# A change to a kernel

A Trainium2 kernel in raw Bass. Each change is traced through the code before it is run; then its result is given, and at the end why.

## The inputs

From the reference program:

~~~python
kernel_name = 'mk_decoder_postln_d1_seqx_r8_4365b9'
~~~

The reference program's inputs, by name, type and shape:

~~~text
x: float32 [8, 128, 128]
ctx_1024: float32 [8, 77, 128]
L0_attn_w_qkv: float32 [128, 3072]
L0_attn_w_conv: float32 [16, 1, 13, 1]
L0_attn_w_fc: float32 [1024, 128]
L0_attn_b_fc: float32 [128]
L0_ffn_gate_w: float32 [128, 8]
L0_ffn_w1: float32 [8, 128, 512]
L0_ffn_b1: float32 [8, 512]
L0_ffn_w2: float32 [8, 512, 128]
L0_ffn_b2: float32 [8, 128]
~~~

## The kernel

This version passes the check below. Parts that the changes do not touch are left out, as marked.

~~~python
from contextlib import ExitStack
import concourse.bass as bass
from concourse import mybir
F32 = mybir.dt.float32
ALU = mybir.AluOpType
ACT = mybir.ActivationFunctionType
AX_X = mybir.AxisListType.X
P = 128
B, N, D = 8, 128, 128
H, DH = 16, 64
M = 32
L = N // M
ITERS = 6
K = 13
S = 77
E, F = 8, 512
FK = F // P
PAIRS = H // 2
HG = H // 4
GROUPS = B * HG
CH = 4
GC = GROUPS // CH
EPS = 1e-5
BANK = 512
def cubic_factors():
    r = 4.0
    for _ in range(60):
        r -= (((r - 7) * r + 15) * r - 13) / ((3 * r - 14) * r + 15)
    return r, r - 7, 13 / r
ROOT, QB, QA = cubic_factors()
def program(nc, x, ctx_in, w_qkv, w_conv, w_fc, b_fc, gate_w, w1, b1, w2, b2, out):
    ctx = ExitStack()
    with ctx:
        def sb(name, shape):
            return ctx.enter_context(nc.sbuf_tensor(name, shape, F32))
        def sem(name):
            return ctx.enter_context(nc.semaphore(name))
        bank = [ctx.enter_context(nc.psum_tensor(f"bank{i}", [P, BANK], F32)) for i in range(8)]
        ident = sb("ident", [P, P])
        eye_a = sb("eye_a", [P, M])
        ones = sb("ones", [1, P])
# ... lines 42 to 45 left out
        WT = sb("WT", [P, 3, PAIRS, D])
        wfc = sb("wfc", [P, PAIRS, D])
        NV = sb("NV", [P, H, D])
        qkl = sb("qkl", [P, PAIRS, 2, B * M])
        GG = sb("GG", [P, B, 2, H, M])
# ... lines 51 to 53 left out
        YT = sb("YT", [P, 2, BANK])
        A2 = sb("A2", [P, GROUPS, M])
        A2T = sb("A2T", [P, GROUPS, M])
        V = sb("V", [P, GROUPS, 2, M])
        MM = sb("MM", [P, GROUPS, 2, M])
        GB = sb("GB", [P, GROUPS, M])
# ... lines 60 to 65 left out
        xb = sb("xb", [P, B, D])
        gw = sb("gw", [P, E])
        w1s = sb("w1s", [P, E, F])
        b1n = sb("b1n", [E * FK, P])
        b1T = sb("b1T", [P, E * FK])
        b2s = sb("b2s", [E, D])
        st = sb("st", [P, 1024])
        prio = sb("prio", [P, E])
        gg_flat = GG[:].rearrange("p b w h m -> p (b w h m)")
        CC = gg_flat[:, 0:4096].rearrange("p (b h m) -> p b h m", b=B, h=H)
        U = gg_flat[:, 4096:8192].rearrange("p (b g d) -> p b g d", b=B, g=HG)
        CT = A1[:].rearrange("p b h m -> p (b h m)").rearrange("p (b g n) -> p b g n", b=B, g=HG)
        xTr = GB[:].rearrange("p g m -> p (g m)").rearrange("p (b n) -> p b n", b=B)
        R = E3
        v_flat = V[:].rearrange("p g w m -> p (g w m)")
        gx = v_flat[0:S, 0:1024].rearrange("p (b n) -> p b n", b=B)
        cwT = v_flat[0:E, 1024:2048]
        w2s = E3[:].rearrange("p b g n -> p (b g n)").rearrange("p (e k d) -> p e k d", e=E, k=FK)
        y = wqkv[:, 0:1024].rearrange("p (b d) -> p b d", b=B)
        x1 = wqkv[:, 1024:2048].rearrange("p (b d) -> p b d", b=B)
        xTn = wqkv[:, 2048:3072]
        x2 = xb
        acc = MM[:].rearrange("p g w m -> p (g w m)")[:, 0:1024].rearrange("p (b d) -> p b d", b=B)
        fin = MM[:].rearrange("p g w m -> p (g w m)")[:, 1024:2048].rearrange("p (b d) -> p b d", b=B)
        hT = [qkl[:].rearrange("p a w c -> p (a w c)").rearrange("p (k t) -> p k t", k=FK),
              gg_flat[:, 0:4096].rearrange("p (k t) -> p k t", k=FK)]
        Pd = qkl[:].rearrange("p a w c -> p (a w c)").rearrange("p (g c) -> p g c", g=GROUPS)
        Qd = WT[:].rearrange("p w a d -> p (w a d)").rearrange("p (s g c) -> p s g c", s=3, g=GC)
        in_x, in_wq, in_wk, in_wv = sem("in_x"), sem("in_wq"), sem("in_wk"), sem("in_wv")
        in_wfc, in_ctx, in_taps, in_bfc = sem("in_wfc"), sem("in_ctx"), sem("in_taps"), sem("in_bfc")
        in_ffn, in_b1, taps_out, in_T = sem("in_ffn"), sem("in_b1"), sem("taps_out"), sem("in_T")
        out_done = sem("out_done")
# ... lines 98 to 121 left out
        PV_mm, MQ_ready, QM_mm, V_ready = sem("PV_mm"), sem("MQ_ready"), sem("QM_mm"), sem("V_ready")
        U_mm, U_even, U_odd = sem("U_mm"), sem("U_even"), sem("U_odd")
        Pd_zero, Qd_zero = sem("Pd_zero"), sem("Qd_zero")
        attn_mm, var_ready, std_ready, x1_ready = sem("attn_mm"), sem("var_ready"), sem("std_ready"), sem("x1_ready")
        x1T_mm, x1T_ready, cs_mm, gx_ready, xa_mm = (sem("x1T_mm"), sem("x1T_ready"), sem("cs_mm"), sem("gx_ready"),
                                                     sem("xa_mm"))
        x2_ready, x2T_mm, x2T_ready = sem("x2_ready"), sem("x2T_mm"), sem("x2T_ready")
        gate_mm, gate_shift, gate_exp, cw_ready = sem("gate_mm"), sem("gate_shift"), sem("gate_exp"), sem("cw_ready")
        cwT_mm, cwT_ready, b2_mm = sem("cwT_mm"), sem("cwT_ready"), sem("b2_mm")
        up_mm, h_ready, down_mm, acc_done, fin_ready = (sem("up_mm"), sem("h_ready"), sem("down_mm"),
                                                        sem("acc_done"), sem("fin_ready"))
        padded = nc.dram_tensor("padded_taps", (H, 2 * P - 1), F32)
        toeplitz = bass.AP(padded, 0, [[1, P], [2 * P - 1, H], [1, N]])
        cols = {}
        at = 0
        for name, n in (("mx2", GROUPS), ("rs2", GROUPS), ("cs", GROUPS), ("rows", GROUPS), ("peak", 2), ("pk", 2),
                        ("prod", 1), ("cinv", 1), ("c", 1), ("mx1", B * H), ("rs1", B * H), ("nm3", B * HG),
                        ("s3", B * HG), ("r3", B * HG), ("bn", 6 * B), ("mv", 2 * B), ("sd", B), ("rstd", B),
                        ("gmx", B), ("grs", B), ("gp", B * E), ("gpm", B), ("gsm", B), ("cw", B * E),
                        ("gm", B * E)):
            cols[name] = (at, n)
            at += n
        def stat(name, lo=0, n=None):
            a, k = cols[name]
            return st[:, a + lo:a + lo + (k if n is None else n)]
        steps = ITERS * CH
        def v_count(k):
            return 5 * (k + 1) if k < steps - CH else 5 * (steps - CH) + k + 1 - (steps - CH)
        def quad(q):
            return slice(M * q, M * (q + 1))
        block = ctx.enter_context(nc.Block())
        @block.sync
        def _(sp):
            sp.dma_start(x_sb[:], x.rearrange("b n d -> n b d")).then_inc(in_x, 16)
            sp.dma_start(wqkv[:, 0:1024], w_qkv[:, 0:1024]).then_inc(in_wq, 16)
            sp.dma_start(wqkv[:, 1024:2048], w_qkv[:, 1024:2048]).then_inc(in_wk, 16)
            sp.dma_start(wqkv[:, 2048:3072], w_qkv[:, 2048:3072]).then_inc(in_wv, 16)
            sp.dma_start(taps[:], w_conv.rearrange("h a k b -> h (a k b)")).then_inc(in_taps, 16)
            sp.dma_start(wfc[:], w_fc.rearrange("(p c) d -> c p d", c=P)).then_inc(in_wfc, 16)
            sp.dma_start(ctxn[:], ctx_in.rearrange("b s d -> s b d")).then_inc(in_ctx, 16)
            sp.dma_start(bfc[:], b_fc.rearrange("(a d) -> a d", a=1).broadcast_to([P, D])).then_inc(in_bfc, 16)
            sp.dma_start(b1n[:], b1.rearrange("e (k p) -> (e k) p", k=FK)).then_inc(in_b1, 16)
            sp.wait_ge(taps_ready, 1)
            sp.dma_start(padded.ap(), tapr[:]).then_inc(taps_out, 16)
            sp.wait_ge(taps_out, 16)
            sp.dma_start(Tt[:], toeplitz).then_inc(in_T, 16)
            sp.dma_start(gw[:], gate_w).then_inc(in_ffn, 16)
            sp.dma_start(b2s[:], b2).then_inc(in_ffn, 16)
            sp.dma_start(w1s[:], w1.rearrange("e d f -> d e f")).then_inc(in_ffn, 16)
            sp.wait_ge(U_mm, B)
            sp.dma_start(w2s, w2.rearrange("e (k p) d -> p e k d", k=FK)).then_inc(in_ffn, 16)
            sp.wait_ge(fin_ready, B)
            sp.dma_start(out.rearrange("b n d -> n b d"), fin).then_inc(out_done, 16)
            sp.wait_ge(out_done, 16)
        @block.gpsimd
        def _(pool):
            nc.gpsimd.memset(ident[:], 0.0).then_inc(zero_done, 1)
            pool.wait_ge(zero_done, 1)
            nc.gpsimd.affine_select(out=ident[:], in_=ident[:], compare_op=ALU.not_equal, fill=1.0, base=0,
                                    pattern=[[-1, P]], channel_multiplier=1).then_inc(ident_ready, 1)
            nc.gpsimd.memset(tapr[:], 0.0).then_inc(taps_zero, 1)
            nc.gpsimd.memset(ones[:], 1.0).then_inc(const_ready, 1)
            for e in range(E):
                nc.gpsimd.memset(prio[:, e:e + 1], float(E - e)).then_inc(const_ready, 1)
            pool.wait_ge(taps_zero, 1)
            pool.wait_ge(in_taps, 16)
            first = P - 1 - K // 2
            nc.gpsimd.tensor_copy(tapr[:, first:first + K], taps[:, ::-1]).then_inc(taps_rev, 1)
            pool.wait_ge(taps_rev, 1)
            nc.gpsimd.tensor_scalar(tapr[:, P - 1:P], tapr[:, P - 1:P], 1.0, None, ALU.add).then_inc(taps_ready, 1)
            pool.wait_ge(ident_ready, 1)
            for q in range(4):
                eye = ident[quad(q), quad(q)]
                nc.gpsimd.tensor_scalar(eye_a[quad(q), :], eye, QA, None, ALU.mult).then_inc(const_ready, 1)
            pool.wait_ge(const_ready, 1 + E + 4)
            pool.wait_ge(xT_ready, 2)
            nc.gpsimd.tensor_copy(xTr, xT[:].rearrange("p (b n) -> p b n", b=B)[:, :, ::-1]).then_inc(xTr_ready, 1)
            pool.wait_ge(in_bfc, 16)
            nc.gpsimd.tensor_tensor(xb[:], x_sb[:], bfc[:].unsqueeze(1).broadcast_to([P, B, D]), ALU.add
                                    ).then_inc(xb_ready, 1)
            pool.wait_ge(GG_mm, H)
            nc.gpsimd.memset(Pd, 0.0).then_inc(Pd_zero, 1)
            pool.wait_ge(NV_mm, 2)
            nc.gpsimd.memset(Qd, 0.0).then_inc(Qd_zero, 1)
            for b in range(B):
                pool.wait_ge(rsum3, b + 1)
                nc.gpsimd.tensor_tensor(E3[:, b], E3[:, b], stat("r3", HG * b, HG).unsqueeze(2)
                                        .broadcast_to([P, HG, N]), ALU.mult).then_inc(attn3_ready, 1)
                pool.wait_ge(rsum1, b + 1)
                nc.gpsimd.tensor_tensor(A1[:, b], A1[:, b], stat("rs1", H * b, H).unsqueeze(2)
                                        .broadcast_to([P, H, M]), ALU.mult).then_inc(A1_ready, 1)
        @block.tensor
        def _(pe):
            mm, tr = nc.tensor.matmul, nc.tensor.transpose
            pe.wait_ge(ident_ready, 1)
            pe.wait_ge(in_x, 16)
            for b in range(B):
                i = tr(bank[b // 4][:, P * (b % 4):P * (b % 4 + 1)], x_sb[:, b, :], ident[:])
# ... lines 220 to 348 left out
            for k in range(steps + 2):
                if k < steps:
                    c = k % CH
                    if k >= CH:
                        pe.wait_ge(V_ready, 5 * (k - CH + 1))
                    if k >= 2:
                        pe.wait_ge(MQ_ready, 5 * (k - 1))
# ... lines 356 to 359 left out
                if k >= 2:
# ... lines 361 to 363 left out
                    if j >= 2:
                        pe.wait_ge(V_ready, v_count(j - 2))
                    for g in range(GC):
                        i = mm(bank[2 + c % 2][:, 64 * g + M * last:64 * g + 64], Qd[:, j % 3, g, :],
                               MM[:, GC * c + g, 1 if last else 0:2, :], start=True, stop=True)
                    i.then_inc(QM_mm, 1)
            for b in range(B):
                if b % 2 == 0:
                    pe.wait_ge(V_ready, v_count(steps - CH + b // 2))
                if b >= 4:
                    pe.wait_ge(U_even if b % 2 == 0 else U_odd, (b - 4) // 2 + 1)
                for g in range(HG):
                    for q in range(4):
                        i = mm(bank[4 + b % 4][quad(q), D * g:D * g + D], V[quad(q), HG * b + g, 1, :], R[quad(q), b, g, :],
                               start=True, stop=True)
                i.then_inc(U_mm, 1)
            for b in range(B):
                pe.wait_ge(U_even if b % 2 == 0 else U_odd, b // 2 + 1)
                for g in range(HG):
                    i = mm(bank[b // 4][:, D * (b % 4):D * (b % 4) + D], CT[:, b, g, :], U[:, b, g, :],
                           start=(g == 0), stop=(g == HG - 1))
# ... lines 385 to 403 left out
            for b in range(B):
                pe.wait_ge(x2_ready, b + 1)
                i = tr(bank[b // 4][:, N * (b % 4):N * (b % 4) + N], x2[:, b, :], ident[:])
                if b % 4 == 3:
                    i.then_inc(x2T_mm, 1)
            pe.wait_ge(in_ffn, 64)
            for b in range(B):
                pe.wait_ge(x2T_ready, b // 4 + 1)
                i = mm(bank[2][:, E * b:E * b + E], xTn[:, N * b:N * b + N], gw[:], start=True, stop=True)
            i.then_inc(gate_mm, 1)
            def up(e):
                for k in range(FK):
                    for t in range(2):
                        n = (e * FK + k) * 2 + t
                        if n >= 4:
                            pe.wait_ge(h_ready, n - 3)
                        mm(bank[n % 4][:], w1s[:, e, P * k:P * k + P], xTn[:, 512 * t:512 * t + 512],
                           start=True, stop=True).then_inc(up_mm, 1)
            def down(e):
                for b in range(B):
                    n = e * 2 + b // 4
                    if b % 4 == 0 and n >= 4:
                        pe.wait_ge(acc_done, 8 + 4 * (n - 3))
                    if b == 0:
                        pe.wait_ge(h_ready, 8 * e + 8)
                    for k in range(FK):
                        i = mm(bank[4 + n % 4][:, D * (b % 4):D * (b % 4) + D], hT[e % 2][:, k, N * b:N * b + N],
                               w2s[:, e, k, :], start=(k == 0), stop=(k == FK - 1))
                    if b % 4 == 3:
                        i.then_inc(down_mm, 1)
            pe.wait_ge(gate_shift, 1)
            up(0)
            pe.wait_ge(cw_ready, 1)
            for b in range(B):
                i = tr(bank[6 + b // 4][0:E, N * (b % 4):N * (b % 4) + N], stat("cw", E * b, E), ident[:])
                if b % 4 == 3:
                    i.then_inc(cwT_mm, 1)
            for b in range(B):
                pe.wait_ge(cwT_ready, b // 4 + 1)
                i = mm(bank[4 + b // 4][:, D * (b % 4):D * (b % 4) + D], cwT[:, N * b:N * b + N], b2s[:],
                       start=True, stop=True)
                if b % 4 == 3:
                    i.then_inc(b2_mm, 1)
            up(1)
            pe.wait_ge(acc_done, 8)
            for e in range(E):
                down(e)
                if e + 2 < E:
                    up(e + 2)
        @block.scalar
        def _(act):
            n_ac = 0
            for p in range(1, PAIRS, 2):
                act.wait_ge(qkl_mm, p + 1)
                nc.scalar.copy(qkl[:, p], bank[(2 + p) % 8][:].rearrange("p (w c) -> p w c", w=2)).then_inc(qkl_odd, 1)
            for n in range(6):
                act.wait_ge(WT_mm, n + 1)
                nc.scalar.copy(WT[:, n // 2, 4 * (n % 2):4 * (n % 2) + 4, :],
                               bank[(4 + n) % 8][:].rearrange("p (a d) -> p a d", a=4)).then_inc(WT_ready, 1)
                if n in (1, 3):
                    i = n // 2
                    act.wait_ge(sim2_shift, i + 1)
                    nc.scalar.activation(A2[:, 16 * i:16 * i + 16], A2[:, 16 * i:16 * i + 16], ACT.Exp,
                                         scale=DH ** -0.5 / L / L).then_inc(sim2_exp, 1)
            for h in range(0, H, 2):
                act.wait_ge(GG_mm, h + 1)
                nc.scalar.copy(GG[:, :, :, h, :].rearrange("p b w m -> p w b m"),
                bank[(2 + h) % 8][:].rearrange("p (w b m) -> p w b m", w=2, b=B)).then_inc(GG_even, 1)
            for n in range(2):
                act.wait_ge(NV_mm, n + 1)
                for w in range(2):
                    i = nc.scalar.copy(NV[:, 8 * n + w:8 * n + 8:2, :],
                                       bank[(5 + n + 2 * w) % 8][:].rearrange("p (a d) -> p a d", a=4))
                    i.then_inc(NV_ready if w else ac, 1)
            for n in range(2):
                act.wait_ge(ctxT_mm, n + 1)
# ... lines 480 to 496 left out
            for s in range(B + 4):
                if s < B:
                    act.wait_ge(sim1_shift, s + 1)
                    nc.scalar.activation(A1[:, s], A1[:, s], ACT.Exp, scale=DH ** -0.5 / L).then_inc(exp1_done, 1)
                    act.wait_ge(max3_ready, s + 1)
                    for g in range(HG):
                        nc.scalar.activation(E3[:, s, g, :], bank[5 + s % 2][:, N * g:N * g + N], ACT.Exp,
                                             bias=stat("nm3", HG * s + g, 1), scale=DH ** -0.5 / L,
                                             accum_out=stat("s3", HG * s + g, 1)).then_inc(exp3_done, 1)
                if 3 <= s < B + 3:
                    act.wait_ge(YT_mm, s - 2)
                    nc.scalar.copy(YT[:, (s - 3) % 2, :], bank[0][:]).then_inc(YT_ready, 1)
                if s >= 4:
                    b = s - 4
                    act.wait_ge(R_mm, b + 1)
                    nc.scalar.copy(R[:, b], bank[3 + b % 2][:].rearrange("p (g d) -> p g d", g=HG)).then_inc(R_ready, 1)
            for p in range(1, PAIRS, 2):
                act.wait_ge(C_mm, p + 1)
                nc.scalar.copy(CC[:, :, 2 * p:2 * p + 2].rearrange("p b h m -> p h b m"), bank[p][:].rearrange("p (h b m) -> p h b m", h=2, b=B)
                               ).then_inc(C_odd, 1)
            for b in range(1, B, 2):
                act.wait_ge(CT_mm, b + 1)
                nc.scalar.copy(CT[:, b], bank[b][:].rearrange("p (g n) -> p g n", g=HG)).then_inc(CT_odd, 1)
            for k in range(steps):
                c, last = k % CH, k >= steps - CH
                act.wait_ge(QM_mm, k + 1)
                nc.scalar.mul(V[:, GC * c:GC * c + GC, last:2, :],
                              bank[2 + c % 2][:].rearrange("p (g w m) -> p g w m", g=GC, w=2)[:, :, last:2, :],
                              0.25).then_inc(V_ready, 1)
                if not last:
                    for q in range(4):
                        nc.scalar.mul(Pd[quad(q), GC * c:GC * c + GC, quad(q)],
                                      bank[2 + c % 2][quad(q), :].rearrange("p (g w m) -> p g w m", g=GC, w=2)[:, :, 0, :],
                                      0.25).then_inc(V_ready, 1)
            for b in range(1, B, 2):
                act.wait_ge(U_mm, b + 1)
                nc.scalar.copy(U[:, b], bank[4 + b % 4][:].rearrange("p (g d) -> p g d", g=HG)).then_inc(U_odd, 1)
            act.wait_ge(var_ready, 1)
            nc.scalar.activation(stat("sd"), stat("sd"), ACT.Sqrt).then_inc(std_ready, 1)
            for n in range(2):
                act.wait_ge(cs_mm, n + 1)
                nc.scalar.activation(gx[:, 4 * n:4 * n + 4, :], bank[2 + n][0:S, :].rearrange("p (b n) -> p b n", b=4),
                                     ACT.Gelu_apprx_tanh).then_inc(gx_ready, 1)
            act.wait_ge(var_ready, 2)
            nc.scalar.activation(stat("sd"), stat("sd"), ACT.Sqrt).then_inc(std_ready, 1)
            act.wait_ge(gate_shift, 1)
            nc.scalar.activation(stat("gp"), stat("gp"), ACT.Exp).then_inc(gate_exp, 1)
            for n in range(E * FK * 2):
                e, k, t = n // 8, n // 2 % FK, n % 2
                act.wait_ge(up_mm, n + 1)
                if e >= 2 and n % 8 == 0:
                    act.wait_ge(down_mm, 2 * (e - 1))
                nc.scalar.activation(hT[e % 2][:, k, 512 * t:512 * t + 512], bank[n % 4][:], ACT.Gelu,
                                     bias=b1T[:, e * FK + k:e * FK + k + 1]).then_inc(h_ready, 1)
            act.wait_ge(var_ready, 3)
            nc.scalar.activation(stat("sd"), stat("sd"), ACT.Sqrt).then_inc(std_ready, 1)
        @block.vector
        def _(dve):
            v = nc.vector
            count = [0]
            def step(ins):
                ins.then_inc(ve, 1)
                count[0] += 1
            def settle():
                dve.wait_ge(ve, count[0])
            for i in range(2):
                dve.wait_ge(xT_mm, i + 1)
                v.tensor_copy(xT[:, BANK * i:BANK * (i + 1)], bank[i][:]).then_inc(xT_ready, 1)
            dve.wait_ge(xT_ready, 2)
            v.tensor_reduce(xl[:], xT[:].rearrange("p (c l) -> p c l", l=L), AX_X, ALU.add).then_inc(xl_ready, 1)
            for p in range(0, PAIRS, 2):
                dve.wait_ge(qkl_mm, p + 1)
                v.tensor_copy(qkl[:, p], bank[(2 + p) % 8][:].rearrange("p (w c) -> p w c", w=2)).then_inc(qkl_even, 1)
            for i in range(2):
                g = slice(16 * i, 16 * i + 16)
# ... lines 572 to 667 left out
            def layer_norm(n, src, dst, ready):
                settle()
                for b in range(B):
                    step(v.bn_stats(stat("bn", 6 * b, 6), src[:, b, :]))
                settle()
                for b in range(B):
                    step(v.bn_aggr(stat("mv", 2 * b, 2), stat("bn", 6 * b, 6)))
                settle()
                v.tensor_scalar(stat("sd"), stat("mv").rearrange("p (b w) -> p b w", w=2)[:, :, 1], EPS, None,
                                ALU.add).then_inc(var_ready, 1)
                dve.wait_ge(std_ready, n + 1)
                step(v.reciprocal(stat("rstd"), stat("sd")))
                settle()
                for b in range(B):
                    v.tensor_scalar(dst[:, b, :], src[:, b, :], stat("mv", 2 * b, 1), stat("rstd", b, 1),
                                    ALU.subtract, ALU.mult).then_inc(ready, 1)
# ... lines 684 to 708 left out
            settle()
            v.tensor_tensor(gp, gl, stat("gmx").unsqueeze(2).broadcast_to(be), ALU.subtract).then_inc(gate_shift, 1)
            dve.wait_ge(gate_exp, 1)
            step(v.tensor_reduce(stat("grs"), gp, AX_X, ALU.add))
# ... lines 713 to 717 left out
            step(v.tensor_reduce(stat("gpm"), gp, AX_X, ALU.max))
            settle()
            step(v.tensor_tensor(gm, gp, stat("gpm").unsqueeze(2).broadcast_to(be), ALU.is_equal))
            settle()
            step(v.tensor_tensor(gm, gm, prio[:].unsqueeze(1).broadcast_to(be), ALU.mult))
            settle()
            step(v.tensor_reduce(stat("gsm"), gm, AX_X, ALU.max))
            settle()
            step(v.tensor_tensor(gm, gm, stat("gsm").unsqueeze(2).broadcast_to(be), ALU.is_equal))
            settle()
            v.tensor_tensor(cw, gm, stat("gpm").unsqueeze(2).broadcast_to(be), ALU.mult).then_inc(cw_ready, 1)
            for n in range(2):
                dve.wait_ge(cwT_mm, n + 1)
                v.tensor_copy(cwT[:, BANK * n:BANK * n + BANK], bank[6 + n][0:E, :]).then_inc(cwT_ready, 1)
            dve.wait_ge(x2_ready, B)
            dve.wait_ge(cw_ready, 1)
            for n in range(2):
                dve.wait_ge(b2_mm, n + 1)
                v.tensor_tensor(acc[:, 4 * n:4 * n + 4, :], x2[:, 4 * n:4 * n + 4, :],
                                bank[4 + n][:].rearrange("p (b d) -> p b d", b=4), ALU.add).then_inc(acc_done, 4)
            for e in range(E):
                for b in range(B):
                    if b % 4 == 0:
                        dve.wait_ge(down_mm, 2 * e + b // 4 + 1)
                    dve.wait_ge(acc_done, 8 * (e + 1) - 7 + b if e else 8)
                    v.scalar_tensor_tensor(out=acc[:, b, :], in0=bank[4 + (2 * e + b // 4) % 4][:, D * (b % 4):D * (b % 4) + D],
                                           scalar=stat("cw", E * b + e, 1), in1=acc[:, b, :],
                                           op0=ALU.mult, op1=ALU.add).then_inc(acc_done, 1)
            dve.wait_ge(acc_done, 8 * (E + 1))
            layer_norm(2, acc, fin, fin_ready)
INS = ["x", "ctx_1024", "L0_attn_w_qkv", "L0_attn_w_conv", "L0_attn_w_fc", "L0_attn_b_fc", "L0_ffn_gate_w",
       "L0_ffn_w1", "L0_ffn_b1", "L0_ffn_w2", "L0_ffn_b2"]
def kernel(**inputs):
    import numpy as np
    import concourse.bacc as bacc
# ... lines 753 to 755 left out
    for name in INS:
        a = np.ascontiguousarray(inputs[name])
        arrays["in_" + name] = a
        args.append(nc.dram_tensor("in_" + name, a.shape, mybir.dt.from_np(a.dtype), kind="ExternalInput").ap())
    args.append(nc.dram_tensor("out_x", (B, N, D), F32, kind="ExternalOutput").ap())
# ... lines 761 to 764 left out
~~~

## The check

Each version is built for the chip and then run in the instruction-level simulator with its race detector on. The run must end, and the outputs must be finite and agree with the reference within bounds. A version can fail by a data race, a semaphore race, a deadlock, NaN or inf, wrong values, a read of memory that it has not written, or a refusal by the build. The simulator fills memory that was never written with NaN and refuses most reads of bytes that still belong to an earlier tile. The race detector takes semaphore waits and drains, with what follows from them, as order. Queue order serves between TensorE's matmuls and transposes, except in the row-tile case below; on another engine it does not order a compute instruction's write after an earlier compute instruction's read, whatever the distance. It also counts as data races, when nothing orders them, two engines on one PSUM bank and 32-partition quadrant, reads included; two matmuls from different row tiles of one tiling mode into one bank and quadrant; and two Pool instructions in which different Q7 cores both read or both write the same 16 partitions, the cores being counted from each operand's start partition. A wait on an engine's compute instruction covers its earlier compute instructions. Most reads of SBUF or PSUM bytes last written under another tensor's name are refused, padding included.

## Change 1, to the kernel above

~~~diff
--- before.py
+++ after.py
@@ -2,6 +2,7 @@
 import concourse.bass as bass
 from concourse import mybir
 F32 = mybir.dt.float32
+U32 = mybir.dt.uint32
 ALU = mybir.AluOpType
 ACT = mybir.ActivationFunctionType
 AX_X = mybir.AxisListType.X
@@ -20,6 +21,7 @@
 GROUPS = B * HG
 CH = 4
 GC = GROUPS // CH
+NB = B * N // P + E - 1
 EPS = 1e-5
 BANK = 512
 def cubic_factors():
@@ -31,8 +33,8 @@
 def program(nc, x, ctx_in, w_qkv, w_conv, w_fc, b_fc, gate_w, w1, b1, w2, b2, out):
     ctx = ExitStack()
     with ctx:
-        def sb(name, shape):
-            return ctx.enter_context(nc.sbuf_tensor(name, shape, F32))
+        def sb(name, shape, dtype=F32):
+            return ctx.enter_context(nc.sbuf_tensor(name, shape, dtype))
         def sem(name):
             return ctx.enter_context(nc.semaphore(name))
         bank = [ctx.enter_context(nc.psum_tensor(f"bank{i}", [P, BANK], F32)) for i in range(8)]
@@ -69,9 +71,17 @@
         b1n = sb("b1n", [E * FK, P])
         b1T = sb("b1T", [P, E * FK])
         b2s = sb("b2s", [E, D])
-        st = sb("st", [P, 1024])
+        st = sb("st", [P, 1152])
         prio = sb("prio", [P, E])
+        before = sb("before", [P, P])
+        ones_pp = sb("ones_pp", [P, P])
+        full_at = sb("full_at", [P, 8])
+        upto = sb("upto", [P, E, E])
+        block_no = sb("block_no", [1, NB])
+        slot_u = sb("slot_u", [P, B], U32)
+        expert_u = sb("expert_u", [1, NB], U32)
         gg_flat = GG[:].rearrange("p b w h m -> p (b w h m)")
+        b1T3 = b1T[:].rearrange("p (e k) -> p e k", e=E)
         CC = gg_flat[:, 0:4096].rearrange("p (b h m) -> p b h m", b=B, h=H)
         U = gg_flat[:, 4096:8192].rearrange("p (b g d) -> p b g d", b=B, g=HG)
         CT = A1[:].rearrange("p b h m -> p (b h m)").rearrange("p (b g n) -> p b g n", b=B, g=HG)
@@ -87,8 +97,13 @@
         x2 = xb
         acc = MM[:].rearrange("p g w m -> p (g w m)")[:, 0:1024].rearrange("p (b d) -> p b d", b=B)
         fin = MM[:].rearrange("p g w m -> p (g w m)")[:, 1024:2048].rearrange("p (b d) -> p b d", b=B)
-        hT = [qkl[:].rearrange("p a w c -> p (a w c)").rearrange("p (k t) -> p k t", k=FK),
-              gg_flat[:, 0:4096].rearrange("p (k t) -> p k t", k=FK)]
+        qk_flat = qkl[:].rearrange("p a w c -> p (a w c)")
+        xs = WT[:].rearrange("p w a d -> p (w a d)")[:, 0:NB * D].rearrange("p (j d) -> p j d", j=NB)
+        xsT = qk_flat[:, 0:NB * P].rearrange("p (j t) -> p j t", j=NB)
+        ys = qk_flat[:, NB * P:2 * NB * P].rearrange("p (j d) -> p j d", j=NB)
+        hn = gg_flat[:, 0:3 * F].rearrange("p (s f) -> p s f", s=3)
+        hT = gg_flat[:, 2048:2048 + 3 * F].rearrange("p (s c) -> p s c", s=3)
+        yg = gg_flat[:, 4096:5120].rearrange("p (b d) -> p b d", b=B)
         Pd = qkl[:].rearrange("p a w c -> p (a w c)").rearrange("p (g c) -> p g c", g=GROUPS)
         Qd = WT[:].rearrange("p w a d -> p (w a d)").rearrange("p (s g c) -> p s g c", s=3, g=GC)
         in_x, in_wq, in_wk, in_wv = sem("in_x"), sem("in_wq"), sem("in_wk"), sem("in_wv")
@@ -128,9 +143,20 @@
         x2_ready, x2T_mm, x2T_ready = sem("x2_ready"), sem("x2T_mm"), sem("x2T_ready")
         gate_mm, gate_shift, gate_exp, cw_ready = sem("gate_mm"), sem("gate_shift"), sem("gate_exp"), sem("cw_ready")
         cwT_mm, cwT_ready, b2_mm = sem("cwT_mm"), sem("cwT_ready"), sem("b2_mm")
-        up_mm, h_ready, down_mm, acc_done, fin_ready = (sem("up_mm"), sem("h_ready"), sem("down_mm"),
-                                                        sem("acc_done"), sem("fin_ready"))
+        route_const, sel_ready, nsel_ready, rank_mm = (sem("route_const"), sem("sel_ready"), sem("nsel_ready"),
+                                                       sem("rank_mm"))
+        slot_ready, expert_ready = sem("slot_ready"), sem("expert_ready")
+        xs_zero, xs_cleared, xs_sent = sem("xs_zero"), sem("xs_cleared"), sem("xs_sent")
+        xs_loaded = [sem(f"xs_loaded{n}") for n in range(3)]
+        xsT_mm, xsT_ready = sem("xsT_mm"), sem("xsT_ready")
+        up_mm, hn_ready, hn_mm, h_ready, down_mm, ys_ready = (sem("up_mm"), sem("hn_ready"), sem("hn_mm"),
+                                                              sem("h_ready"), sem("down_mm"), sem("ys_ready"))
+        yg_loaded = [sem(f"yg_loaded{b}") for b in range(B)]
+        ys_sent, base_ready, acc_ready, fin_ready = (sem("ys_sent"), sem("base_ready"),
+                                                                sem("acc_ready"), sem("fin_ready"))
         padded = nc.dram_tensor("padded_taps", (H, 2 * P - 1), F32)
+        xs_dram = nc.dram_tensor("sorted_tokens", (NB * P, D), F32)
+        ys_dram = nc.dram_tensor("sorted_outputs", (NB * P, D), F32)
         toeplitz = bass.AP(padded, 0, [[1, P], [2 * P - 1, H], [1, N]])
         cols = {}
         at = 0
@@ -138,7 +164,8 @@
                         ("prod", 1), ("cinv", 1), ("c", 1), ("mx1", B * H), ("rs1", B * H), ("nm3", B * HG),
                         ("s3", B * HG), ("r3", B * HG), ("bn", 6 * B), ("mv", 2 * B), ("sd", B), ("rstd", B),
                         ("gmx", B), ("grs", B), ("gp", B * E), ("gpm", B), ("gsm", B), ("cw", B * E),
-                        ("gm", B * E)):
+                        ("gm", B * E), ("nsel", E), ("cmp", E * 8), ("nb", E), ("cum", E), ("start", E),
+                        ("slots", B * E), ("slot", B), ("bcmp", NB * E), ("bexp", NB)):
             cols[name] = (at, n)
             at += n
         def stat(name, lo=0, n=None):
@@ -146,7 +173,9 @@
             return st[:, a + lo:a + lo + (k if n is None else n)]
         steps = ITERS * CH
         def v_count(k):
-            return 5 * (k + 1) if k < steps - CH else 5 * (steps - CH) + k + 1 - (steps - CH)
+            return 5 * (k + 1) if k < steps - CH else 5 * (steps - CH) + 4 * (k + 1 - (steps - CH))
+        def slot_rows(t):
+            return t.ap().rearrange("(j p) d -> p j d", p=P)
         def quad(q):
             return slice(M * q, M * (q + 1))
         block = ctx.enter_context(nc.Block())
@@ -170,6 +199,15 @@
             sp.dma_start(w1s[:], w1.rearrange("e d f -> d e f")).then_inc(in_ffn, 16)
             sp.wait_ge(U_mm, B)
             sp.dma_start(w2s, w2.rearrange("e (k p) d -> p e k d", k=FK)).then_inc(in_ffn, 16)
+            sp.wait_ge(xs_zero, 1)
+            sp.dma_start(slot_rows(xs_dram), xs).then_inc(xs_cleared, 16)
+            sp.wait_ge(xs_sent, 16 * B)
+            for n in range(3):
+                js = slice(5 * n, 5 * n + 5)
+                sp.dma_start(xs[:, js, :], slot_rows(xs_dram)[:, js, :]).then_inc(xs_loaded[n], 16)
+            for j in range(NB):
+                sp.wait_ge(ys_ready, j + 1)
+                sp.dma_start(slot_rows(ys_dram)[:, j, :], ys[:, j, :]).then_inc(ys_sent, 16)
             sp.wait_ge(fin_ready, B)
             sp.dma_start(out.rearrange("b n d -> n b d"), fin).then_inc(out_done, 16)
             sp.wait_ge(out_done, 16)
@@ -183,6 +221,18 @@
             nc.gpsimd.memset(ones[:], 1.0).then_inc(const_ready, 1)
             for e in range(E):
                 nc.gpsimd.memset(prio[:, e:e + 1], float(E - e)).then_inc(const_ready, 1)
+            nc.gpsimd.memset(before[:], 1.0).then_inc(route_const, 1)
+            nc.gpsimd.memset(ones_pp[:], 1.0).then_inc(route_const, 1)
+            nc.gpsimd.memset(upto[:], 0.0).then_inc(route_const, 1)
+            for k in range(8):
+                nc.gpsimd.memset(full_at[:, k:k + 1], float(P * k)).then_inc(route_const, 1)
+            for j in range(NB):
+                nc.gpsimd.memset(block_no[:, j:j + 1], float(j)).then_inc(route_const, 1)
+            pool.wait_ge(route_const, 3 + 8 + NB)
+            nc.gpsimd.affine_select(out=before[:], in_=before[:], compare_op=ALU.is_gt, fill=0.0, base=0,
+                                    pattern=[[1, P]], channel_multiplier=-1).then_inc(route_const, 1)
+            for e in range(E):
+                nc.gpsimd.memset(upto[:, e, 0:e + 1], 1.0).then_inc(route_const, 1)
             pool.wait_ge(taps_zero, 1)
             pool.wait_ge(in_taps, 16)
             first = P - 1 - K // 2
@@ -210,6 +260,19 @@
                 pool.wait_ge(rsum1, b + 1)
                 nc.gpsimd.tensor_tensor(A1[:, b], A1[:, b], stat("rs1", H * b, H).unsqueeze(2)
                                         .broadcast_to([P, H, M]), ALU.mult).then_inc(A1_ready, 1)
+            pool.wait_ge(QM_mm, steps)
+            nc.gpsimd.memset(xs, 0.0).then_inc(xs_zero, 1)
+            pool.wait_ge(x2_ready, B)
+            pool.wait_ge(xs_cleared, 16)
+            pool.wait_ge(slot_ready, 1)
+            for b in range(B):
+                nc.gpsimd.indirect_dma_start(out=xs_dram.ap(), out_offset=bass.IndirectOffsetOnAxis(slot_u[:, b:b + 1], 0),
+                                             in_=x2[:, b, :], in_offset=None).then_inc(xs_sent, 16)
+            pool.wait_ge(ys_sent, 16 * NB)
+            for b in range(B):
+                nc.gpsimd.indirect_dma_start(out=yg[:, b, :], out_offset=None, in_=ys_dram.ap(),
+                                             in_offset=bass.IndirectOffsetOnAxis(slot_u[:, b:b + 1], 0)
+                                             ).then_inc(yg_loaded[b], 16)
         @block.tensor
         def _(pe):
             mm, tr = nc.tensor.matmul, nc.tensor.transpose
@@ -373,9 +436,8 @@
                 if b >= 4:
                     pe.wait_ge(U_even if b % 2 == 0 else U_odd, (b - 4) // 2 + 1)
                 for g in range(HG):
-                    for q in range(4):
-                        i = mm(bank[4 + b % 4][quad(q), D * g:D * g + D], V[quad(q), HG * b + g, 1, :], R[quad(q), b, g, :],
-                               start=True, stop=True)
+                    i = mm(bank[4 + b % 4][:, D * g:D * g + D], Pd[:, HG * b + g, :], R[:, b, g, :],
+                           start=True, stop=True)
                 i.then_inc(U_mm, 1)
             for b in range(B):
                 pe.wait_ge(U_even if b % 2 == 0 else U_odd, b // 2 + 1)
@@ -411,28 +473,15 @@
                 pe.wait_ge(x2T_ready, b // 4 + 1)
                 i = mm(bank[2][:, E * b:E * b + E], xTn[:, N * b:N * b + N], gw[:], start=True, stop=True)
             i.then_inc(gate_mm, 1)
-            def up(e):
-                for k in range(FK):
-                    for t in range(2):
-                        n = (e * FK + k) * 2 + t
-                        if n >= 4:
-                            pe.wait_ge(h_ready, n - 3)
-                        mm(bank[n % 4][:], w1s[:, e, P * k:P * k + P], xTn[:, 512 * t:512 * t + 512],
-                           start=True, stop=True).then_inc(up_mm, 1)
-            def down(e):
-                for b in range(B):
-                    n = e * 2 + b // 4
-                    if b % 4 == 0 and n >= 4:
-                        pe.wait_ge(acc_done, 8 + 4 * (n - 3))
-                    if b == 0:
-                        pe.wait_ge(h_ready, 8 * e + 8)
-                    for k in range(FK):
-                        i = mm(bank[4 + n % 4][:, D * (b % 4):D * (b % 4) + D], hT[e % 2][:, k, N * b:N * b + N],
-                               w2s[:, e, k, :], start=(k == 0), stop=(k == FK - 1))
-                    if b % 4 == 3:
-                        i.then_inc(down_mm, 1)
-            pe.wait_ge(gate_shift, 1)
-            up(0)
+            pe.wait_ge(route_const, 3 + 8 + NB + 1 + E)
+            pe.wait_ge(sel_ready, 1)
+            for b in range(B - 1):
+                later = stat("gm", E * b, E).unsqueeze(1).broadcast_to([P, B - 1 - b, E])
+                mm(bank[3][:, E * (b + 1):B * E], ones_pp[:], later, start=(b == 0), stop=False,
+                   skip_group_check=True)
+            mm(bank[3][:, 0:B * E], before[:], stat("gm"), start=False, stop=True, skip_group_check=True)
+            pe.wait_ge(nsel_ready, 1)
+            mm(bank[2][:, B * E:B * E + E], ones_pp[:], stat("nsel"), start=True, stop=True).then_inc(rank_mm, 1)
             pe.wait_ge(cw_ready, 1)
             for b in range(B):
                 i = tr(bank[6 + b // 4][0:E, N * (b % 4):N * (b % 4) + N], stat("cw", E * b, E), ident[:])
@@ -444,12 +493,39 @@
                        start=True, stop=True)
                 if b % 4 == 3:
                     i.then_inc(b2_mm, 1)
-            up(1)
-            pe.wait_ge(acc_done, 8)
-            for e in range(E):
-                down(e)
-                if e + 2 < E:
-                    up(e + 2)
+            pe.wait_ge(expert_ready, 1)
+            experts = [pe.value_load(expert_u[0:1, j:j + 1], min_val=0, max_val=E - 1) for j in range(NB)]
+            pe.wait_ge(slot_ready, 1)
+            for j in range(NB):
+                pe.wait_ge(xs_loaded[j // 5], 16)
+                i = tr(bank[j // 4][:, P * (j % 4):P * (j % 4) + P], xs[:, j, :], ident[:])
+                if j % 4 == 3 or j == NB - 1:
+                    i.then_inc(xsT_mm, 1)
+            pe.wait_ge(base_ready, 2)
+            for s in range(NB + 2):
+                if s < NB:
+                    if s == 0:
+                        pe.wait_ge(xsT_ready, 4)
+                    if s >= 2:
+                        pe.wait_ge(hn_ready, s - 1)
+                    mm(bank[s % 2][:], xsT[:, s, :], w1s[:, experts[s], :], start=True, stop=True).then_inc(up_mm, 1)
+                if 1 <= s < NB + 1:
+                    j = s - 1
+                    pe.wait_ge(hn_ready, j + 1)
+                    if j >= 2:
+                        pe.wait_ge(h_ready, FK * (j - 1))
+                    for k in range(FK):
+                        i = tr(bank[2 + j % 2][:, P * k:P * k + P], hn[:, j % 3, P * k:P * k + P], ident[:])
+                    i.then_inc(hn_mm, 1)
+                if s >= 2:
+                    j = s - 2
+                    pe.wait_ge(h_ready, FK * (j + 1))
+                    if j >= 2:
+                        pe.wait_ge(ys_ready, j - 1)
+                    for k in range(FK):
+                        i = mm(bank[4 + j % 2][:, 0:D], hT[:, j % 3, P * k:P * k + P], w2s[:, experts[j], k, :],
+                               start=(k == 0), stop=(k == FK - 1))
+                    i.then_inc(down_mm, 1)
         @block.scalar
         def _(act):
             n_ac = 0
@@ -520,14 +596,14 @@
             for k in range(steps):
                 c, last = k % CH, k >= steps - CH
                 act.wait_ge(QM_mm, k + 1)
-                nc.scalar.mul(V[:, GC * c:GC * c + GC, last:2, :],
-                              bank[2 + c % 2][:].rearrange("p (g w m) -> p g w m", g=GC, w=2)[:, :, last:2, :],
-                              0.25).then_inc(V_ready, 1)
                 if not last:
-                    for q in range(4):
-                        nc.scalar.mul(Pd[quad(q), GC * c:GC * c + GC, quad(q)],
-                                      bank[2 + c % 2][quad(q), :].rearrange("p (g w m) -> p g w m", g=GC, w=2)[:, :, 0, :],
-                                      0.25).then_inc(V_ready, 1)
+                    nc.scalar.mul(V[:, GC * c:GC * c + GC],
+                                  bank[2 + c % 2][:].rearrange("p (g w m) -> p g w m", g=GC, w=2),
+                                  0.25).then_inc(V_ready, 1)
+                for q in range(4):
+                    ps = bank[2 + c % 2][quad(q), :].rearrange("p (g w m) -> p g w m", g=GC, w=2)
+                    nc.scalar.mul(Pd[quad(q), GC * c:GC * c + GC, quad(q)], ps[:, :, 1 if last else 0, :],
+                                  0.25).then_inc(V_ready, 1)
             for b in range(1, B, 2):
                 act.wait_ge(U_mm, b + 1)
                 nc.scalar.copy(U[:, b], bank[4 + b % 4][:].rearrange("p (g d) -> p g d", g=HG)).then_inc(U_odd, 1)
@@ -541,13 +617,15 @@
             nc.scalar.activation(stat("sd"), stat("sd"), ACT.Sqrt).then_inc(std_ready, 1)
             act.wait_ge(gate_shift, 1)
             nc.scalar.activation(stat("gp"), stat("gp"), ACT.Exp).then_inc(gate_exp, 1)
-            for n in range(E * FK * 2):
-                e, k, t = n // 8, n // 2 % FK, n % 2
-                act.wait_ge(up_mm, n + 1)
-                if e >= 2 and n % 8 == 0:
-                    act.wait_ge(down_mm, 2 * (e - 1))
-                nc.scalar.activation(hT[e % 2][:, k, 512 * t:512 * t + 512], bank[n % 4][:], ACT.Gelu,
-                                     bias=b1T[:, e * FK + k:e * FK + k + 1]).then_inc(h_ready, 1)
+            act.wait_ge(expert_ready, 1)
+            experts = [act.value_load(expert_u[0:1, j:j + 1], min_val=0, max_val=E - 1) for j in range(NB)]
+            for j in range(NB):
+                act.wait_ge(hn_mm, j + 1)
+                if j >= 3:
+                    act.wait_ge(down_mm, j - 2)
+                for k in range(FK):
+                    nc.scalar.activation(hT[:, j % 3, P * k:P * k + P], bank[2 + j % 2][:, P * k:P * k + P], ACT.Gelu,
+                                         bias=b1T3[:, experts[j], k:k + 1]).then_inc(h_ready, 1)
             act.wait_ge(var_ready, 3)
             nc.scalar.activation(stat("sd"), stat("sd"), ACT.Sqrt).then_inc(std_ready, 1)
         @block.vector
@@ -723,9 +801,40 @@
             settle()
             step(v.tensor_reduce(stat("gsm"), gm, AX_X, ALU.max))
             settle()
-            step(v.tensor_tensor(gm, gm, stat("gsm").unsqueeze(2).broadcast_to(be), ALU.is_equal))
-            settle()
+            v.tensor_tensor(gm, gm, stat("gsm").unsqueeze(2).broadcast_to(be), ALU.is_equal).then_inc(sel_ready, 1)
+            dve.wait_ge(sel_ready, 1)
+            v.tensor_reduce(stat("nsel"), gm.rearrange("p b e -> p e b"), AX_X, ALU.add).then_inc(nsel_ready, 1)
             v.tensor_tensor(cw, gm, stat("gpm").unsqueeze(2).broadcast_to(be), ALU.mult).then_inc(cw_ready, 1)
+            dve.wait_ge(route_const, 3 + 8 + NB + 1 + E)
+            dve.wait_ge(rank_mm, 1)
+            ee = [P, E, E]
+            cmp3 = stat("cmp").rearrange("p (e k) -> p e k", e=E)
+            step(v.tensor_tensor(cmp3, bank[2][:, B * E:B * E + E].unsqueeze(2).broadcast_to(ee),
+                                 full_at[:].unsqueeze(1).broadcast_to(ee), ALU.is_gt))
+            settle()
+            step(v.tensor_reduce(stat("nb"), cmp3, AX_X, ALU.add))
+            settle()
+            step(v.tensor_tensor(cmp3, upto[:], stat("nb").unsqueeze(1).broadcast_to(ee), ALU.mult))
+            settle()
+            step(v.tensor_reduce(stat("cum"), cmp3, AX_X, ALU.add))
+            settle()
+            step(v.tensor_tensor(stat("start"), stat("cum"), stat("nb"), ALU.subtract))
+            bcmp = stat("bcmp")[0:1, :].rearrange("p (j e) -> p j e", j=NB)
+            step(v.tensor_tensor(bcmp, stat("cum")[0:1, :].unsqueeze(1).broadcast_to([1, NB, E]),
+                                 block_no[:].unsqueeze(2).broadcast_to([1, NB, E]), ALU.is_le))
+            settle()
+            step(v.tensor_reduce(stat("bexp")[0:1, :], bcmp, AX_X, ALU.add))
+            slots = stat("slots").rearrange("p (b e) -> p b e", b=B)
+            step(v.scalar_tensor_tensor(out=slots, in0=stat("start").unsqueeze(1).broadcast_to(be), scalar=float(P),
+                                        in1=bank[3][:, 0:B * E].rearrange("p (b e) -> p b e", b=B),
+                                        op0=ALU.mult, op1=ALU.add))
+            settle()
+            v.tensor_scalar(expert_u[:], stat("bexp")[0:1, :], float(E - 1), None, ALU.min).then_inc(expert_ready, 1)
+            step(v.tensor_tensor(slots, slots, gm, ALU.mult))
+            settle()
+            step(v.tensor_reduce(stat("slot"), slots, AX_X, ALU.add))
+            settle()
+            v.tensor_copy(slot_u[:], stat("slot")).then_inc(slot_ready, 1)
             for n in range(2):
                 dve.wait_ge(cwT_mm, n + 1)
                 v.tensor_copy(cwT[:, BANK * n:BANK * n + BANK], bank[6 + n][0:E, :]).then_inc(cwT_ready, 1)
@@ -734,16 +843,28 @@
             for n in range(2):
                 dve.wait_ge(b2_mm, n + 1)
                 v.tensor_tensor(acc[:, 4 * n:4 * n + 4, :], x2[:, 4 * n:4 * n + 4, :],
-                                bank[4 + n][:].rearrange("p (b d) -> p b d", b=4), ALU.add).then_inc(acc_done, 4)
-            for e in range(E):
-                for b in range(B):
-                    if b % 4 == 0:
-                        dve.wait_ge(down_mm, 2 * e + b // 4 + 1)
-                    dve.wait_ge(acc_done, 8 * (e + 1) - 7 + b if e else 8)
-                    v.scalar_tensor_tensor(out=acc[:, b, :], in0=bank[4 + (2 * e + b // 4) % 4][:, D * (b % 4):D * (b % 4) + D],
-                                           scalar=stat("cw", E * b + e, 1), in1=acc[:, b, :],
-                                           op0=ALU.mult, op1=ALU.add).then_inc(acc_done, 1)
-            dve.wait_ge(acc_done, 8 * (E + 1))
+                                bank[4 + n][:].rearrange("p (b d) -> p b d", b=4), ALU.add).then_inc(base_ready, 1)
+            for n in range(4):
+                w = 4 if n < 3 else NB - 12
+                dve.wait_ge(xsT_mm, n + 1)
+                v.tensor_copy(xsT[:, 4 * n:4 * n + w, :], bank[n][:, 0:P * w].rearrange("p (j t) -> p j t", j=w)
+                              ).then_inc(xsT_ready, 1)
+            for s in range(NB + 2):
+                if s < NB:
+                    dve.wait_ge(up_mm, s + 1)
+                    if s >= 3:
+                        dve.wait_ge(hn_mm, s - 2)
+                    v.tensor_copy(hn[:, s % 3, :], bank[s % 2][:]).then_inc(hn_ready, 1)
+                if s >= 2:
+                    j = s - 2
+                    dve.wait_ge(down_mm, j + 1)
+                    v.tensor_copy(ys[:, j, :], bank[4 + j % 2][:, 0:D]).then_inc(ys_ready, 1)
+            dve.wait_ge(base_ready, 2)
+            for b in range(B):
+                dve.wait_ge(yg_loaded[b], 16)
+                v.scalar_tensor_tensor(out=acc[:, b, :], in0=yg[:, b, :], scalar=stat("gpm", b, 1), in1=acc[:, b, :],
+                                       op0=ALU.mult, op1=ALU.add).then_inc(acc_ready, 1)
+            dve.wait_ge(acc_ready, B)
             layer_norm(2, acc, fin, fin_ready)
 INS = ["x", "ctx_1024", "L0_attn_w_qkv", "L0_attn_w_conv", "L0_attn_w_fc", "L0_attn_b_fc", "L0_ffn_gate_w",
        "L0_ffn_w1", "L0_ffn_b1", "L0_ffn_w2", "L0_ffn_b2"]
~~~

### Trace

1. The diff in order.
- U32, NB = 8 + 7 = 15; `sb` takes a dtype; `st` grows to 1152; seven small tensors are added.
- Views: `xs` in WT; `xsT`, `ys` in qkl; `hn`, `hT`, `yg` in GG.
- Semaphores for routing, sorting and gather; DRAM `sorted_tokens`, `sorted_outputs`; new `stat` columns; `v_count` changed.
- SP: clear, load and store DMAs. Pool: constants, memset of `xs`, scatters, gathers.
- PE: U matmul from Pd; rank matmuls in banks 2 and 3; transposes in banks 0-3; expert loop in banks 0-5.
- ACT: last-step writes go to Pd; Gelu per block. DVE: routing arithmetic, copies, final combine.

2. Does the V_ready count still match? steps = 24. Steps 0-19 give 1 + 4 = 5, reaching 100. Steps 20-23 give 4 each, reaching 116. `v_count(20)` = 104, `v_count(21)` = 108, `v_count(23)` = 116. PE's `5 * (k - CH + 1)` peaks at k = 23 with 100, matching step 19. QM at j = 23 waits for 108, covering all ACT reads of its bank at step 21. The counts agree.

3. Is U the same from Pd? Last-step QM writes columns 64g+32..64g+63, and ACT reads `ps[:, :, 1, :]`, exactly those. They land on Pd's diagonal quadrants; the off-diagonals hold the Pool zeros. The product over 128 rows therefore gives each quadrant V^T R. Overwriting Pd at step k follows `QM_mm` k+1, and a wait on a PE instruction covers its earlier ones. U for b = 6 and 7 waits for 116. One full matmul also removes the row tiles.

4. Could clearing `xs` hit Qd in use? Pool waits `QM_mm` 24, the last Qd read. `xs` takes 1920 of WT's 3072 columns. The Qd writers precede the QM matmuls that consume them, though the deciding lines are partly left out: kernel. `xsT` and `ys` take 3840 of qkl's 4096; DVE writes them after `xsT_mm`, later on PE than every U read of Pd. `hn` ends at 1536, `hT` covers 2048-3583, `yg` covers 4096-5119: disjoint. Their earlier CC and U users precede the projection matmuls. All names are views of the same tensors.

5. Constants. Pool raises `route_const` by 3 + 8 + 15 = 26 and waits for 26, then select and eight memsets reach 35. PE and DVE wait for 3+8+15+1+8 = 35. `before[p, i]` keeps 1 where i - p > 0, so lhsT counts earlier tokens. `upto[:, e, 0:e+1]` gives an inclusive prefix. Concurrent Pool writes use disjoint columns and the same start partition.

6. Do the rank matmuls accumulate correctly? b = 0 writes bank 3 columns 8-63 with start=True; b = 3 adds to 32-63; b = 6 adds to 56-63. The last adds `before` over 0-63 with start=False. Columns 0-7 had never been written in this group. The Trainium skill's PSUM page says the first flag clears bits over the whole 2 KiB bank on written quadrants, and a clear bit means overwrite. So 0-7 get the right count. The 3-D moving operand beside a 2-D output already occurs in `MM[:, ..., 0:2, :]`; step 0 is only a read pattern.

7. Bank 2 still holds gate logits when columns 64-71 are written. `nsel_ready` follows DVE's logit work, since `gate_shift`, `gate_exp` and `sel_ready` chain it. Bank 3's write waits `sel_ready`. This replaces the removed `gate_shift` wait. Banks 2 and 3 are reused for `xsT` only after `slot_ready`, later than DVE's reads.

8. Routing arithmetic. A total of 300 exceeds 0, 128, 256: 3 blocks. A total of 1024 gives 8. The sum of ceilings is at most 15. `cum <= j` counts finished experts; trailing blocks give 8, clipped to 7. `start` is produced one instruction before `bcmp`, and the settle after that covers it before `slots`. Rewriting `cmp3` follows a settle on its reduce. `slots` has one PSUM input and one SBUF input. Columns: 791 before `nsel`, then 8+64+24+64+8+120+15 gives 1094, below 1152. Integers stay below 1920, exact in fp32.

9. DRAM path. Clear DMA, then `xs_cleared` 16, `x2_ready` 8, `slot_ready`, eight scatters to 128, then SP reload. Do the eight scatters race among themselves? Slots are unique: block base plus rank differs for every token, so written rows are disjoint. A detector treating each destination as the whole tensor would object; the Trainium skill states only the duplicate-index danger. This remains residual risk. SP waits for the full 128, so shared `xs_sent` is sound; likewise `ys_sent` reaches 240. Each `xs_loaded` and `yg_loaded` has one DMA. Padding rows hold zeros, so `ys` is finite.

10. Expert loop. Transposes at j = 3, 7, 11, 14 signal four times; DVE copies widths 4, 4, 4, 3. s = 0: up writes bank 0 after `xsT_ready` 4. s = 7: up waits `hn_ready` 6 (bank 1 freed from block 5); transpose of 6 waits `h_ready` 20 (blocks 0-4, bank 2 free); down of 5 waits `ys_ready` 4 (block 3, bank 5 free). `hn` slot 1 waits `hn_mm` 5, past block 4. ACT for j = 6 waits `down_mm` 4, past block 3 in `hT` slot 0. s = 16: down of 14 waits `h_ready` 60, all of them. `base_ready` 2 protects banks 4 and 5 at first use.

11. Could the order deadlock? PE raises `rank_mm` before its `cwT_ready` wait, and DVE finishes the slots before copying cwT. At s = 4 PE needs `ys_ready` 1, which DVE raises at s = 2 from down of block 0, issued by PE at s = 2. SP's `w2s` load precedes its `xs_zero` wait, so `in_ffn` reaches 64. No cycle appears.

12. Operands. `expert_u` is written before both engines load it. Matmul reads `w1s` and `w2s` at register offsets; ACT takes a register-offset [P,1] bias. The Trainium skill does not say whether that bias may be register-held, nor does it limit 15 live values. Moving width is at most 512 and output is within one bank. The SBUF growth is about 2 KiB; the full total is partly left out: kernel.

13. Final combine: `yg` waits its own semaphore, `gpm` is the selected gate weight, and `acc` waits `base_ready` 2; `acc_ready` 8 precedes the norm. Bias b2 is already added through `cw`.

14. No fault follows from the printed code. The riskiest new access is the set of scatters into `sorted_tokens`, closed by unique slots and `sp.wait_ge(xs_sent, 16 * B)`. Next come the register-offset bias and the unsummed SBUF. The forecast is a pass.

Verdict before the run: it passes the check (chance of passing: 77 in 100).

### Result

The version passed the check.

## Why change 1 passed

A near version failed with a semaphore race:

~~~text
SemaphoreRace: DVE (I-4016) waits for semaphore $221 yg_loaded >= 16, which can be met by Pool (I-248) (incremented it to 16) and also by Pool (I-269) (incremented it to 128): on hardware the wait may pass after either.
~~~

From that version to this one (the hunks that bear on the fault; 2 others are left out):

~~~diff
--- before.py
+++ after.py
@@ -147,9 +147,11 @@
                                                        sem("rank_mm"))
         slot_ready, expert_ready = sem("slot_ready"), sem("expert_ready")
-        xs_zero, xs_cleared, xs_sent, xs_loaded = sem("xs_zero"), sem("xs_cleared"), sem("xs_sent"), sem("xs_loaded")
+        xs_zero, xs_cleared, xs_sent = sem("xs_zero"), sem("xs_cleared"), sem("xs_sent")
+        xs_loaded = [sem(f"xs_loaded{n}") for n in range(3)]
         xsT_mm, xsT_ready = sem("xsT_mm"), sem("xsT_ready")
         up_mm, hn_ready, hn_mm, h_ready, down_mm, ys_ready = (sem("up_mm"), sem("hn_ready"), sem("hn_mm"),
                                                               sem("h_ready"), sem("down_mm"), sem("ys_ready"))
-        ys_sent, yg_loaded, base_ready, acc_ready, fin_ready = (sem("ys_sent"), sem("yg_loaded"), sem("base_ready"),
+        yg_loaded = [sem(f"yg_loaded{b}") for b in range(B)]
+        ys_sent, base_ready, acc_ready, fin_ready = (sem("ys_sent"), sem("base_ready"),
                                                                 sem("acc_ready"), sem("fin_ready"))
         padded = nc.dram_tensor("padded_taps", (H, 2 * P - 1), F32)
@@ -272,5 +273,5 @@
                 nc.gpsimd.indirect_dma_start(out=yg[:, b, :], out_offset=None, in_=ys_dram.ap(),
                                              in_offset=bass.IndirectOffsetOnAxis(slot_u[:, b:b + 1], 0)
-                                             ).then_inc(yg_loaded, 16)
+                                             ).then_inc(yg_loaded[b], 16)
         @block.tensor
         def _(pe):
@@ -861,5 +862,5 @@
             dve.wait_ge(base_ready, 2)
             for b in range(B):
-                dve.wait_ge(yg_loaded, 16 * (b + 1))
+                dve.wait_ge(yg_loaded[b], 16)
                 v.scalar_tensor_tensor(out=acc[:, b, :], in0=yg[:, b, :], scalar=stat("gpm", b, 1), in1=acc[:, b, :],
                                        op0=ALU.mult, op1=ALU.add).then_inc(acc_ready, 1)
~~~

The easiest place to break was the hand-over of the eight gathers into `yg`. Pool issues them back to back with no wait between them, and DVE consumes them one at a time.

The near version put all eight on one `yg_loaded` and waited `16 * (b + 1)`. Its message concerns the wait for 16, so b = 0. Pool I-248 "incremented it to 16", and I-269 "incremented it to 128", the total of eight gathers. The Trainium skill's DMA page says why this matters: up to 16 engines finish independently, so a later DMA's increments can fill an earlier one's count. DVE could then read `yg[:, 0, :]` before all of it landed.

The passing version gives each gather `.then_inc(yg_loaded[b], 16)` and waits `dve.wait_ge(yg_loaded[b], 16)`. Only that gather can meet that wait.

Other shared semaphores are safe because the wait takes the full total: `xs_sent` at 16 * 8 = 128 and `ys_sent` at 16 * 15 = 240. The deciding rule is that a wait must not be reachable by another DMA's increment that is ordered neither after the wait nor after the increments it counts. The message shows such a case, and the skill page supports it.

The trace in hindsight. The forecast was right. Step 9 decided it: "Each `xs_loaded` and `yg_loaded` has one DMA", with the full-total waits 128 and 240. It closed the real risk in one clause, while step 14 ranked the scatters first.



The pass settles three doubts for the checker: scatters into disjoint rows of `sorted_tokens`, the register-offset bias and 15 loaded values, and the unsummed SBUF space. It does not show how the first two run on a chip.

Step 4 rests partly on left-out lines for the earlier users of WT and GG, and step 12 for the SBUF total.

To carry over. When a change issues several DMAs without waits between them and consumes their results one by one, check that each partial wait has its own semaphore. A shared semaphore is safe where the wait takes the total of all the DMAs on it.
